# A change to a kernel

A Trainium2 kernel in Tile. Each change is traced through the code before it is run; then its result is given, and at the end why.

## The inputs

From the reference program:

~~~python
kernel_name = 'mk_adj_resnorm_d1_adj_512_9267eb'
def setup_inputs(seed: int = 0):
    np.random.seed(seed)
    _w = jnp.asarray
    def _rec_inputs():
        import jax
        import jax.numpy as jnp
        _gk = jax.random.key(seed)
        x = -0.0002928 + 1 * jax.random.normal(jax.random.fold_in(_gk, 1), (16, 1024, 512), jnp.float32)
        _w = (1.0 + jnp.arange(1024, dtype=jnp.float32)) ** -0.5
        _w = _w / _w.mean()
        _pij = jnp.clip(0.00390625 * _w[:, None] * _w[None, :], 0.0, 1.0)
        _a = jax.random.uniform(jax.random.fold_in(_gk, 2), (1024, 1024)) < _pij
        _af = _a.astype(jnp.float32)
        adj = _af
        return x, adj
    x, adj = _rec_inputs()
    def _L0_gnn_setup():
        import jax, jax.numpy as jnp
        import numpy as np
        B, N, D, H = (4, 2048, 512, 8)
        HD = D // H
        key = jax.random.key(seed)
        ks = jax.random.split(key, 10)
        x = jax.random.normal(ks[0], (B, N, D), dtype=jnp.float32)
        adj = (jax.random.uniform(ks[1], (N, N)) < 0.1).astype(jnp.float32)
        s = 1.0 / np.sqrt(D)
        Wq = jax.random.normal(ks[2], (D, D), dtype=jnp.float32) * s
        Wk = jax.random.normal(ks[3], (D, D), dtype=jnp.float32) * s
        Wv = jax.random.normal(ks[4], (D, D), dtype=jnp.float32) * s
        Wo = jax.random.normal(ks[5], (D, D), dtype=jnp.float32) * s
        bq = jnp.zeros((D,), jnp.float32)
        bk = jnp.zeros((D,), jnp.float32)
        bv = jnp.zeros((D,), jnp.float32)
        bo = jnp.zeros((D,), jnp.float32)
        return {'x': x, 'adj': adj, 'Wq': Wq, 'bq': bq, 'Wk': Wk, 'bk': bk, 'Wv': Wv, 'bv': bv, 'Wo': Wo, 'bo': bo}
    _L0_gnn_all = _L0_gnn_setup()
    _L0_gnn_in = {k: v for k, v in _L0_gnn_all.items() if k in ('Wq', 'bq', 'Wk', 'bk', 'Wv', 'bv', 'Wo', 'bo', )}
    del _L0_gnn_all
    return {
        "x": x,
        "adj": adj,
        "L0_gnn_Wq": _L0_gnn_in["Wq"],
        "L0_gnn_bq": _L0_gnn_in["bq"],
        "L0_gnn_Wk": _L0_gnn_in["Wk"],
        "L0_gnn_bk": _L0_gnn_in["bk"],
        "L0_gnn_Wv": _L0_gnn_in["Wv"],
        "L0_gnn_bv": _L0_gnn_in["bv"],
        "L0_gnn_Wo": _L0_gnn_in["Wo"],
        "L0_gnn_bo": _L0_gnn_in["bo"],
    }
~~~

## The kernel

This version passes the check below. Parts that the changes do not touch are left out, as marked.

~~~python
from contextlib import ExitStack
import concourse.bass as bass
import concourse.tile as tile
from concourse import mybir
from concourse.bass import ds, ts
from concourse.bass_types import dram_disjoint_views
from concourse.masks import make_identity
from concourse._compat import with_exitstack
F32 = mybir.dt.float32
BF16 = mybir.dt.bfloat16
I32 = mybir.dt.int32
AF = mybir.ActivationFunctionType
OP = mybir.AluOpType
AX = mybir.AxisListType
HEADS = 8
EPS = 1e-5
NEG = 1e9
LIMIT = 31.0
RANGE = 1e-25, 1e25
OWN = (2, 1, 2, 3, 4, 5, 5, 7)
BLOCKS = (0, 0, 0, 0, 0, 0, 1, 5)
DEGREE = (8, 8, 8, 8, 8, 8, 16, 80)
AHEAD = 8
KG_BUFS, Q_BUFS, QT_BUFS, PV_BUFS, Y_BUFS = 8, 5, 3, 5, 6
NO_ROW = 65536.0
LONE, ONE_KEY, ONE_KEY_AT = 64, 1, (7, 4)
LAZY = 2
SPILL = range(102, 112)
AHEAD_LAST = 11
ROWS = 3
EARLY = 13
FIRST = 11
LEAD_IN = 39
FRONT_BY = -14
SEGMENT = 64
TOP = 8
ADJ_AT = {-36: (0,), -35: (1, 2), -34: (3, 4), -33: (5,), -32: (6, 7)}
CHECKS_AT = -27
BIAS_AT = -8
REST_FROM = {7: -24, 6: -9}
PRODUCT = 0.86
SUM = 0.87
TRANSPOSE = 0.44
LEAD_SHARE = 3.3
START_SHARE = 2.0
LAST_SHARE = 3.0
P = 128
def tile_general(tc, ident, W, wk, wv, bias_qk, bo_bc, x, adj, out):
    nc = tc.nc
    B, N, D = x.shape
    HD = D // HEADS
    NPAIR = D // P
    NT = N // P
    HALF = N // 2
    scale = 1.0 / HD ** 0.5
    with tc.tile_pool(name="gwork", bufs=1) as work, tc.tile_pool(name="gsmall", bufs=2) as small, \
            tc.tile_pool(name="gpsum", bufs=1, space=bass.MemoryType.PSUM) as psum:
        W = dict(W)
        for name, w in (("k", wk), ("v", wv)):
            W[name] = work.tile([P, NPAIR, D], F32, name=f"g_w{name}")
            nc.sync.dma_start(W[name], w.rearrange("(c p) e -> p c e", p=P))
        neg_half = work.tile([P, 1], F32, name="g_neg_half")
        nc.gpsimd.memset(neg_half, -0.5)
        with tc.For_i(0, B, 1) as b:
            xs = work.tile([P, NT, D], F32, name="g_x")
            nc.sync.dma_start(xs, x[ds(b, 1), :, :].rearrange("o (t p) d -> p (o t) d", p=P))
            xT = work.tile([P, NPAIR, N], F32, name="g_xT")
            for c in range(NPAIR):
                p = psum.tile([P, 2, HALF], F32, tag="g_big", name=f"g_pxT_{c}", bufs=3)
                for t in range(NT):
                    nc.tensor.transpose(p[:, t // 4, ts(t % 4, P)], xs[:, t, ts(c, P)], ident)
                nc.vector.tensor_copy(xT[:, c, :], p.rearrange("p a n -> p (a n)"))
            v = work.tile([P, NT, D], F32, name="g_v")
            for t in range(NT):
                p = psum.tile([P, 2, HALF], F32, tag="g_big", name=f"g_pv_{t}", bufs=3)
                for c in range(NPAIR):
                    nc.tensor.matmul(p[:, 0, :], xT[:, c, ts(t, P)], W["v"][:, c, :], start=(c == 0), stop=(c == NPAIR - 1))
                nc.scalar.copy(v[:, t, :], p[:, 0, :])
            oT = work.tile([P, NPAIR, N], F32, name="g_oT")
            for hp in range(NPAIR):
                qk = []
                for i, name in enumerate("qk"):
                    p = psum.tile([P, 2, HALF], F32, tag="g_big", name=f"g_p{name}_{hp}", bufs=3)
                    for c in range(NPAIR):
                        for n in range(2):
                            nc.tensor.matmul(
                                p[:, n, :], W[name][:, c, ts(hp, P)], xT[:, c, ts(n, HALF)],
                                start=(c == 0), stop=(c == NPAIR - 1),
                            )
                    s = work.tile([P, N], F32, tag=f"g_{name}T", name=f"g_{name}T_{hp}")
                    k = i * NPAIR + hp
                    nc.vector.tensor_scalar(
                        s, p.rearrange("p a n -> p (a n)"), bias_qk[:, k:k + 1], scale if i == 0 else 1.0,
                        op0=OP.add, op1=OP.mult,
                    )
                    qk.append(s)
                q, k = qk
                for qt in range(NT):
                    m = work.tile([P, N], F32, tag="g_m", name=f"g_m_{hp}_{qt}", bufs=2)
                    nc.sync.dma_start(m, adj[ds(qt * P, P), :])
                    nc.gpsimd.tensor_scalar(m, m, -1.0, NEG, op0=OP.add, op1=OP.mult)
                    av = psum.tile([P, P], F32, tag="g_av", name=f"g_av_{hp}_{qt}")
                    for h in range(2):
                        sc = psum.tile([P, 2, HALF], F32, tag="g_big", name=f"g_sc_{hp}_{qt}_{h}", bufs=3)
                        for n in range(2):
                            nc.tensor.matmul(
                                sc[:, n, :], q[ts(h, HD), ts(qt, P)], k[ts(h, HD), ts(n, HALF)], start=True, stop=True
                            )
                        e = work.tile([P, N], F32, tag="g_e", name=f"g_e_{hp}_{qt}_{h}", bufs=2)
                        st = small.tile([P, 3], F32, name="g_st")
# ... lines 111 to 117 left out
                        pt = psum.tile([P, 2, HALF], F32, tag="g_big", name=f"g_pt_{hp}_{qt}_{h}", bufs=3)
                        for t in range(NT):
                            nc.tensor.transpose(pt[:, t // 4, ts(t % 4, P)], e[:, ts(t, P)], ident)
                        eT = work.tile([P, NT, P], F32, tag="g_eT", name=f"g_eT_{hp}_{qt}_{h}", bufs=2)
# ... lines 122 to 128 left out
            for t in range(NT):
                p = psum.tile([P, 2, HALF], F32, tag="g_big", name=f"g_po_{t}", bufs=3)
# ... lines 131 to 135 left out
                stats = small.tile([P, nc.vector.BN_STATS_DIM], F32, name="g_stats")
                mv = small.tile([P, nc.vector.BN_AGGR_DIM], F32, name="g_mv")
                nc.vector.bn_stats(stats, y)
                nc.vector.bn_aggr(mv, stats)
                rstd = small.tile([P, 1], F32, name="g_rstd")
# ... lines 141 to 159 left out
):
    nc = tc.nc
    B, N, D = x.shape
    HD = D // HEADS
    NPAIR = D // P
    NT = N // P
    HALF = N // 2
# ... lines 167 to 169 left out
    NS = sum(BLOCKS)
    NB = NS + sum(OWN)
    first = [sum(BLOCKS[:t]) for t in range(NT)]
    SHORT = [t for t in range(NT) if not BLOCKS[t]]
    SHORT_KEYS = max(OWN[t] for t in SHORT)
# ... lines 175 to 177 left out
        own.append(own[-1] + (OWN[t - 1] if t > len(SHORT) else SHORT_KEYS))
    NK = own[-1] + OWN[-1]
    NBT = NB - OWN[ONE_KEY]
    assert OWN[ONE_KEY] == 1 and BLOCKS[ONE_KEY] == 0
    const = ctx.enter_context(tc.tile_pool(name="const", bufs=1))
    ident = const.tile([P, P], F32, name="ident")
    make_identity(nc, ident)
    W = {}
    for name in "qo":
        W[name] = const.tile([P, NPAIR, D], F32, name=f"w{name}")
    bias_qk = const.tile([P, 2 * NPAIR], F32, name="bias_qk")
    bo_bc = const.tile([P, D], F32, name="bo_bc")
    flag = const.tile([1, 1], I32, name="flag")
    def broadcast(t, v):
        nc.scalar.dma_start(t, bass.AP(tensor=v.tensor, offset=v.offset, ap=[[0, P], [1, D]]))
    def load_w(t, w):
        nc.scalar.dma_start(t, w.rearrange("(c p) e -> p c e", p=P))
    with ExitStack() as main:
        one = main.enter_context(tc.tile_pool(name="one", bufs=1))
        work = main.enter_context(tc.tile_pool(name="work", bufs=1))
        small = main.enter_context(tc.tile_pool(name="small", bufs=4))
        psum = main.enter_context(tc.tile_pool(name="psum", bufs=1, space=bass.MemoryType.PSUM))
        dram = main.enter_context(tc.tile_pool(name="dram", bufs=1, space=bass.MemoryType.DRAM))
        def fill_psum(name):
            return psum.tile([P, HALF], F32, tag="fill", name=name, bufs=4)
        neg_half = one.tile([P, 1], F32, name="neg_half")
        nc.gpsimd.memset(neg_half, -0.5)
        neg_one = one.tile([P, 1], F32, name="neg_one")
        nc.gpsimd.memset(neg_one, -1.0)
        mean = one.tile([P, 1], F32, name="mean")
        nc.gpsimd.memset(mean, 1.0 / N)
        SPAN = N
        place = one.tile([P, SPAN], F32, name="place")
        nc.gpsimd.iota(place, pattern=[[1, SPAN]], base=1, channel_multiplier=0, allow_small_or_imprecise_dtypes=True)
        placed = one.tile([P, max(BLOCKS)], F32, name="placed")
        nc.gpsimd.iota(placed, pattern=[[P, max(BLOCKS)]], base=1, channel_multiplier=1, allow_small_or_imprecise_dtypes=True)
        query = one.tile([P, NT], F32, name="query")
        nc.gpsimd.iota(query, pattern=[[P, NT]], base=0, channel_multiplier=1, allow_small_or_imprecise_dtypes=True)
        before = one.tile([P, P], F32, name="before")
        bq_bc = one.tile([P, D], F32, name="bq_bc")
        bk_norm = one.tile([P, 1], F32, name="bk_norm")
        B11, B21, B22, T1, T2, T3, T4 = (
            work.tile([P, 2, D], F32, tag=name, name=name, bufs=1) for name in ("b11", "b21", "b22", "t1", "t2", "t3", "t4")
        )
        B12 = [None]
        sums = one.tile([P, NS, P], F32, name="sums")
        key_row = one.tile([P, NS + NK], I32, name="key_row")
        query_row, query_row0 = (one.tile([P, NS], I32, name=name) for name in ("query_row", "query_row0"))
        absent = one.tile([P, NK], F32, name="absent")
        check = one.tile([P, 2 * NT + 2], F32, name="check")
        lone = one.tile([P, 1], F32, name="lone")
        lone_norm = one.tile([P, B], F32, name="lone_norm")
        ends = one.tile([P, 2, B], F32, name="ends")
        asked, ranked = (one.tile([P, NT, 2 + TOP], F32, name=name) for name in ("asked", "ranked"))
        key, rank = (one.tile([P, NT], F32, name=name) for name in ("key", "rank"))
        rank_row, asked_row = (one.tile([P, NT], I32, name=name) for name in ("rank_row", "asked_row"))
        ADJ = []
        gmax = one.tile([P, B], F32, name="gmax")
        kv_rows = [dram.tile([N + 1, 2 * D], F32, name=f"kv_rows_{i}") for i in range(ROWS)]
        q_rows = [dram.tile([N, D], F32, name=f"q_rows_{i}") for i in range(ROWS)]
        order = dram.tile([N, 2 + TOP], F32, name="order")
        kv_views = [dram_disjoint_views(rows, NT) for rows in kv_rows]
        order_views = dram_disjoint_views(order, NT)
        out_views = dram_disjoint_views(out, B * NT)
        x_rows = x.rearrange("b n d -> (b n) d")
        spill = [dram.tile([P, D], F32, name=f"spill_{i}") for i in range(len(SPILL))]
        residual = [dram.tile([P, D], F32, name=f"residual_{i}") for i in range(B * NT - SPILL[0])]
        zeros = work.tile([P, D + HEADS], F32, tag="pv0", name="zeros", bufs=3)
        nc.gpsimd.memset(zeros, 0.0)
        bias_rows = work.tile([2 * NPAIR, D + HEADS], F32, tag="pv0", name="bias_rows", bufs=3)[:, 0:P]
        bv_rows = work.tile([NPAIR, D + HEADS], F32, tag="pv0", name="bv_rows", bufs=3)[:, 0:P]
        def loads():
            load_w(W["q"], wq)
            broadcast(bq_bc, bq)
            nc.vector.tensor_scalar(bq_bc, bq_bc, scale, None, op0=OP.mult)
            yield
            B12[0] = work.tile([P, 2, D], F32, tag="kv", name="b12", bufs=5)
            load_w(B11, wk[0:HD2, :])
            load_w(B21, wk[HD2:D, :])
            load_w(B12[0], wv[0:HD2, :])
            load_w(B22, wv[HD2:D, :])
            for _ in range(5):
                yield
            load_w(W["o"], wo)
            for i in range(ROWS):
                nc.scalar.dma_start(kv_rows[i][N:N + 1, 0:D], zeros[0:1, 0:D])
                if i:
                    nc.scalar.dma_start(q_rows[i][ds(ONE_KEY * P, P), :], zeros[:, 0:D])
            nc.vector.tensor_scalar(before, place[:, 0:P], -1.0, query[:, 0:1], op0=OP.add, op1=OP.is_gt)
            yield
            nc.vector.tensor_tensor(T1, B12[0], B11, op=OP.subtract)
            nc.vector.tensor_tensor(T2, B22, T1, op=OP.subtract)
            combined.append(True)
            yield
            nc.vector.tensor_tensor(T3, B22, B12[0], op=OP.subtract)
            nc.vector.tensor_tensor(T4, B21, T2, op=OP.subtract)
            yield
            broadcast(bo_bc, bo)
            nc.scalar.dma_start(bias_rows[0:NPAIR, :], bq.rearrange("(c p) -> c p", p=P))
            nc.scalar.dma_start(bias_rows[NPAIR:, :], bk.rearrange("(c p) -> c p", p=P))
            nc.scalar.dma_start(bv_rows, bv.rearrange("(c p) -> c p", p=P))
        def bias_setup():
            bk_bc = work.tile([P, D], F32, tag="y", name="bk_bc", bufs=Y_BUFS)
            broadcast(bk_bc, bk)
            yield
            n4 = small.tile([P, NPAIR], F32, name="bk_norms", bufs=1)
            nc.vector.tensor_tensor(bk_bc, bk_bc, bk_bc, op=OP.mult)
            nc.vector.tensor_reduce(n4, bk_bc.rearrange("p (h d) -> p h d", d=P), axis=AX.X, op=OP.add)
            nc.vector.tensor_reduce(bk_norm, n4, axis=AX.X, op=OP.max)
            yield
            pb = fill_psum("pb")
            nc.tensor.transpose(pb[:, 0:2 * NPAIR], bias_rows, ident[:2 * NPAIR, :2 * NPAIR])
            nc.tensor.transpose(pb[:, 2 * NPAIR:3 * NPAIR], bv_rows, ident[:NPAIR, :NPAIR])
            yield
            nc.vector.tensor_copy(bias_qk, pb[:, 0:2 * NPAIR])
            bv_col = one.tile([P, NPAIR], F32, name="bv_col")
            nc.vector.tensor_copy(bv_col, pb[:, 2 * NPAIR:3 * NPAIR])
            bvb = work.tile([P, NPAIR, P], F32, tag="y", name="bvb", bufs=Y_BUFS)
            nc.vector.tensor_copy(bvb, bv_col[:, :, None].to_broadcast([P, NPAIR, P]))
            yield
            pb = fill_psum("pb3")
            for c in range(NPAIR):
                nc.tensor.matmul(pb, bvb[:, c, :], W["o"][:, c, :], start=(c == 0), stop=(c == NPAIR - 1))
            yield
            nc.vector.tensor_tensor(bo_bc, pb, bo_bc, op=OP.add)
        now, plan, rest, urgent, known, waiting, combined = [0], {}, {}, [], [], [], []
        def later(k, fn):
            plan.setdefault(now[0] + k, []).append(fn)
        def later_last(k, fn):
            rest.setdefault(now[0] + k, []).append(fn)
        def most(t, scratch, copied):
            nc.vector.tensor_tensor(scratch, ADJ[t], place, op=OP.mult)
            nc.vector.max(out=asked[:, t, 2:], in_=scratch)
            nc.scalar.activation(copied, ADJ[t], AF.Copy, accum_out=asked[:, t, 1:2])
        def ranks():
            yield
            for t in range(NT):
                ADJ.append(work.tile([P, N], F32, tag="kvg", name=f"adj_{t}", bufs=KG_BUFS))
                nc.gpsimd.dma_start(ADJ[t], adj[ds(t * P, P), :])
            nc.gpsimd.dma_start(order.rearrange("(p t) c -> p (t c)", p=P), zeros[:, 0:(2 + TOP) * NT])
            nc.vector.tensor_copy(asked[:, :, 0], query)
            keys, row = (work.tile([P, N], F32, tag="kv", name=name, bufs=5) for name in ("keys", "key_of"))
            while now[0] <= max(ADJ_AT):
                for t in ADJ_AT.get(now[0], ()):
                    most(t, keys, row)
                yield
            nc.vector.scalar_tensor_tensor(key, asked[:, :, 1], float(N), query, op0=OP.mult, op1=OP.add)
            nc.vector.tensor_copy(keys.rearrange("p (t q) -> p t q", t=NT), key[:, :, None].to_broadcast([P, NT, P]))
            yield
            pk = [fill_psum(f"pkeys_{i}") for i in range(2)]
            for t in range(NT):
                nc.tensor.matmul(pk[t // 4][:, ts(t % 4, P)], keys[:, ts(t, P)], ident, start=True, stop=True)
            for i in range(2):
                nc.scalar.copy(row[:, ts(i, HALF)], pk[i])
            yield
            def scatter(t):
                nc.gpsimd.indirect_dma_start(
                    out=order_views[t], out_offset=bass.IndirectOffsetOnAxis(ap=rank_row[:, t:t + 1], axis=0),
                    in_=asked[:, t, :], in_offset=None,
                )
            for t in range(NT):
                nc.vector.scalar_tensor_tensor(
                    keys, row, key[:, t:t + 1], place[:, 0:1].to_broadcast([P, N]), op0=OP.is_lt, op1=OP.min, accum_out=rank[:, t:t + 1]
                )
                if t:
                    nc.vector.tensor_copy(rank_row[:, t - 1:t], rank[:, t - 1:t])
                    scatter(t - 1)
                if t % 3 == 2:
                    yield
            nc.vector.tensor_copy(rank_row[:, NT - 1:NT], rank[:, NT - 1:NT])
            scatter(NT - 1)
            yield
            nc.sync.dma_start(ranked[:, 2:, :], order[2 * P:, :].rearrange("(t p) c -> p t c", p=P))
            nc.sync.dma_start(ranked[0:LONE, 0, :], order[0:LONE, :])
            nc.sync.dma_start(ranked[LONE:, 0, :], order[LONE + P:2 * P, :])
            nc.sync.dma_start(ranked[:, ONE_KEY, :], order[LONE:LONE + P, :])
            yield
            yield
            nc.vector.tensor_copy(asked_row, ranked[:, :, 0])
            known.append(True)
            nc.vector.tensor_scalar(lone, ranked[:, 0, 1:2], 0.0, None, op0=OP.is_le)
            nc.vector.tensor_scalar(check[:, 2 * NT:2 * NT + 1], ranked[:, 1, 1:2], 0.0, None, op0=OP.is_le)
            short = len(SHORT)
            off = small.tile([P, NT, 1], F32, name="no_key", bufs=1)
            nc.vector.tensor_scalar(off, ranked[:, :, 2:3], 0.0, N + 1.0, op0=OP.is_le, op1=OP.mult)
            nc.vector.tensor_tensor(ranked[:, :, 2:3], ranked[:, :, 2:3], off, op=OP.add)
            nc.vector.tensor_scalar(ranked[:, :, 2:], ranked[:, :, 2:], -1.0, None, op0=OP.add)
            yield
            for tiles, K in ((slice(0, short), SHORT_KEYS), *((slice(t, t + 1), OWN[t]) for t in range(short, NT))):
                n = tiles.stop - tiles.start
                rows, at = ranked[:, tiles, 2:2 + K], own[tiles.start]
                missing = absent[:, at:at + n * K].rearrange("p (t k) -> p t k", t=n)
                nc.vector.tensor_scalar(missing, rows, 0.0, None, op0=OP.is_lt)
                nc.vector.scalar_tensor_tensor(
                    key_row[:, NS + at:NS + at + n * K].rearrange("p (t k) -> p t k", t=n), missing, NO_ROW, rows,
                    op0=OP.mult, op1=OP.max,
                )
            nc.vector.tensor_scalar(absent, absent, -NEG, None, op0=OP.mult)
            for t in SHORT:
                nc.vector.tensor_scalar(
                    check[:, NT + t:NT + t + 1], ranked[:, t, 1:2], -float(OWN[t]), 0.0, op0=OP.add, op1=OP.max
                )
            listed.update(SHORT)
        def checks():
            for t in range(NT):
                a = ADJ[t]
                nc.scalar.activation(a, a, AF.Square, bias=neg_one, scale=2.0)
                nc.scalar.activation(a, a, AF.Square, bias=neg_one, accum_out=check[:, t:t + 1])
                yield
        listed = set()
        def edges(t):
            nb, J, K = BLOCKS[t], DEGREE[t], OWN[t]
            tag, bufs = ("kvg", KG_BUFS) if J > 16 else ("kv", 5)
            v = work.tile([P, N], F32, tag=tag, name=f"codes_{t}", bufs=bufs)
            nc.gpsimd.indirect_dma_start(
                out=v, out_offset=None, in_=adj, in_offset=bass.IndirectOffsetOnAxis(ap=asked_row[:, t:t + 1], axis=0)
            )
            for _ in range(3):
                yield
            nc.vector.tensor_tensor(v, v, place, op=OP.mult)
            of = v[:, 0:nb * P]
            st = small.tile([P, 4], F32, name="est")
            deg, end, lim, off = (st[:, i:i + 1] for i in range(4))
            kl = small.tile([P, J + 3], F32, tag=f"kl{J}", name=f"kl_{t}", bufs=1)
            yield
            if J > SEGMENT:
                assert J <= N // SEGMENT * 16 <= D
                found = work.tile([P, D], F32, tag="o", name=f"found_{t}", bufs=2)[:, 0:N // SEGMENT * 16]
                for i in range(N // SEGMENT):
                    piece, top = v[:, ts(i, SEGMENT)], found[:, ts(i, 16)]
                    nc.vector.max(out=top[:, 0:8], in_=piece)
                    nc.vector.scalar_tensor_tensor(piece, piece, top[:, 7:8], piece, op0=OP.is_lt, op1=OP.mult)
                    nc.vector.max(out=top[:, 8:16], in_=piece)
                    if i % 4 == 3:
                        yield
                v = found
            for r in range(J // 8):
                nc.vector.max(out=kl[:, ts(r, 8)], in_=v)
                if r < J // 8 - 1:
                    nc.vector.scalar_tensor_tensor(
                        v, v, kl[:, r * 8 + 7:r * 8 + 8], v, op0=OP.is_lt, op1=OP.mult
                    )
                    if J <= SEGMENT or r % 3 == 2:
                        yield
            if J > SEGMENT:
                nc.vector.tensor_scalar(found[:, 0:J], kl[:, 0:J], 0.0, None, op0=OP.is_gt)
                nc.vector.tensor_reduce(st[:, 0:1], found[:, 0:J], axis=AX.X, op=OP.add)
                nc.vector.tensor_tensor(check[:, 2 * NT + 1:], ranked[:, t, 1:2], st[:, 0:1], op=OP.subtract)
            nc.vector.tensor_scalar(deg, ranked[:, t, 1:2], -float(K), 0.0, op0=OP.add, op1=OP.max)
            yield
            po = fill_psum(f"poff_{t}")
            nc.tensor.matmul(po[:, 0:1], before, deg, start=True, stop=True)
            yield
            nc.vector.tensor_copy(off, po[:, 0:1])
            nc.vector.tensor_scalar(kl[:, J:J + 1], po[:, 0:1], -float(K), None, op0=OP.add)
            nc.vector.tensor_copy(kl[:, J + 1:J + 2], ranked[:, t, 0:1])
            nc.vector.tensor_copy(kl[:, J + 2:J + 3], query[:, t:t + 1])
            nc.vector.tensor_tensor(end, off, deg, op=OP.add)
            nc.vector.tensor_scalar(lim, end, -float(nb * P), 0.0, op0=OP.add, op1=OP.max)
            nc.vector.scalar_tensor_tensor(
                check[:, NT + t:NT + t + 1], deg, float(K - J), lim, op0=OP.add, op1=OP.max
            )
            o, span = of, place[:, 0:nb * P]
            nc.vector.tensor_scalar(o, span, off, None, op0=OP.is_gt)
            nc.vector.scalar_tensor_tensor(o, span, end, o, op0=OP.is_le, op1=OP.mult)
            yield
            step = min(nb, HALF // (J + 3))
            assert step * J <= D
            for i0 in range(0, nb, step):
                n = min(step, nb - i0)
                g0 = first[t] + i0
                pg = fill_psum(f"pe_{t}_{i0}")
                g = pg[:, 0:n * (J + 3)].rearrange("p (n j) -> p n j", n=n)
                for i in range(n):
                    nc.tensor.matmul(g[:, i, :], of[:, ts(i0 + i, P)], kl, start=True, stop=True)
                yield
                e = small.tile([P, 2, n], F32, tag=f"ee{n}", name=f"ee_{t}_{i0}", bufs=1)
                m = work.tile([P, D], F32, tag="qk", name=f"em_{t}_{i0}", bufs=2)[:, 0:n * J].rearrange("p (n j) -> p n j", n=n)
                nc.vector.tensor_tensor(e[:, 0, :], placed[:, i0:i0 + n], g[:, :, J], op=OP.subtract)
                nc.vector.tensor_tensor(
                    m, place[:, None, 0:J].to_broadcast([P, n, J]), e[:, 0, :, None].to_broadcast([P, n, J]),
                    op=OP.is_equal,
                )
                nc.vector.tensor_tensor(m, g[:, :, 0:J], m, op=OP.mult)
                nc.vector.tensor_reduce(e[:, 1, :], m, axis=AX.X, op=OP.add)
                nc.vector.tensor_scalar(e[:, 1, :], e[:, 1, :], -1.0, None, op0=OP.add)
                nc.vector.tensor_scalar(e[:, 0, :], e[:, 1, :], 0.0, NO_ROW, op0=OP.is_lt, op1=OP.mult)
                nc.vector.tensor_tensor(key_row[:, g0:g0 + n], e[:, 1, :], e[:, 0, :], op=OP.max)
                nc.vector.tensor_copy(query_row[:, g0:g0 + n], g[:, :, J + 2])
                nc.vector.tensor_copy(query_row0[:, g0:g0 + n], g[:, :, J + 1])
            for i0 in range(0, nb, 4):
                n = min(4, nb - i0)
                pt = fill_psum(f"pof_{t}_{i0}")
                for i in range(n):
                    nc.tensor.transpose(pt[:, ts(i, P)], of[:, ts(i0 + i, P)], ident)
                yield
                nc.scalar.copy(
                    sums[:, first[t] + i0:first[t] + i0 + n, :], pt[:, 0:n * P].rearrange("p (n q) -> p n q", n=n)
                )
            listed.add(t)
        X, XT, SX, KV, VSUM, NRM, Y, OT, PS = {}, {}, {}, {}, {}, {}, {}, {}, {}
        set_up = {}
        def load_x(b, t):
            if b < B:
                if b and not known:
                    waiting.append((b, t))
                    return
                X[b, t] = work.tile([P, D], F32, tag="x", name=f"x_{b}_{t}", bufs=3)
                if b:
                    gather_x(X[b, t], b, t)
                else:
                    nc.sync.dma_start(X[b, t], x[b, ds(t * P, P), :])
        def transpose_x(b, t):
            def pe():
                xs = X.pop((b, t))
                p = fill_psum(f"pxT_{b}_{t}")
                for c in range(NPAIR):
                    nc.tensor.transpose(p[:, ts(c, P)], xs[:, ts(c, P)], ident)
                def out():
                    XT[b, t] = work.tile([P, D], F32, tag="xT", name=f"xT_{b}_{t}", bufs=4)
                    nc.scalar.copy(XT[b, t], p)
                    n = b * NT + t + 3
                    if b * NT + t >= SPILL[0]:
                        nc.sync.dma_start(residual[b * NT + t - SPILL[0]], xs)
                        later(2, lambda: load_x(n // NT, n % NT))
                    else:
                        load_x(n // NT, n % NT)
                    if t % 2 and (b, t) != (0, 1):
                        later(1, combine)
                def combine():
                    s = [work.tile([P, HD2], F32, tag=f"s{i}", name=f"s{i}_{b}_{t}", bufs=1 + i // 4) for i in (1, 2, 3, 4)]
                    x0, x1 = XT[b, t - 1], XT[b, t]
                    nc.vector.tensor_tensor(s[0], x1[:, 0:HD2], x1[:, HD2:D], op=OP.add)
                    nc.vector.tensor_tensor(s[2], x0[:, 0:HD2], x1[:, 0:HD2], op=OP.subtract)
                    nc.vector.tensor_tensor(s[1], s[0], x0[:, 0:HD2], op=OP.subtract)
                    nc.vector.tensor_tensor(s[3], x0[:, HD2:D], s[1], op=OP.subtract)
                    SX[b, t // 2] = s
                later(1, out)
            return [(TRANSPOSE, pe, lambda: (b, t) in X)]
        def product(name, lhs, w, out):
            def unit(c):
                if c == 0:
                    PS[name] = fill_psum(name)
                p = PS[name]
                nc.tensor.matmul(p, lhs(c), w[:, c, :], start=(c == 0), stop=(c == NPAIR - 1))
                if c == NPAIR - 1:
                    del PS[name]
                    later(1, lambda: out(p))
            return [(PRODUCT, lambda c=c: unit(c), None) for c in range(NPAIR)]
        def squares(name, s, sums, scale=1.0):
            for h in range(NPAIR):
                sq = work.tile([P, P], F32, tag="sq", name=f"sq_{name}_{h}", bufs=2)
                nc.scalar.activation(sq, s[:, ts(h, P)], AF.Square, scale=scale, accum_out=sums[:, h:h + 1])
        def norm(b, t, k):
            if b not in NRM:
                NRM[b] = work.tile([P, NT, NPAIR], F32, tag="nrm", name=f"nrm_{b}", bufs=2)
            squares(f"k_{b}_{t}", k, NRM[b][:, t, :])
        def pair(b, j):
            tt = 2 * j, 2 * j + 1
            R = {}
            def new_kv(i):
                KV[b, tt[i]] = work.tile([P, 2 * D], F32, tag="kv", name=f"kv_{b}_{tt[i]}", bufs=5)
                return KV[b, tt[i]]
            def out_q(i, p):
                assert gathered[0] >= NBT * (b - ROWS + 1)
                tag, bufs = ("q", 2) if b or j else ("y", Y_BUFS)
                q = work.tile([P, D], F32, tag=tag, name=f"q_{b}_{tt[i]}", bufs=bufs)
                nc.vector.scalar_tensor_tensor(q, p, scale, bq_bc, op0=OP.mult, op1=OP.add)
                later(1, lambda: nc.sync.dma_start(q_rows[b % ROWS][ds(tt[i] * P, P), :], q))
            def out_k(i, p):
                kv = new_kv(i)
                nc.scalar.copy(kv[:, 0:D], p)
                later_last(1, lambda: norm(b, tt[i], kv[:, 0:D]))
            def out_v(i, p):
                nc.scalar.copy(KV[b, tt[i]][:, D:], p)
                send(i)
# ... lines 554 to 567 left out
            def add_v():
                kv = [KV.pop((b, t))[:, D:] for t in tt]
                if j == 0:
                    VSUM[b] = work.tile([P, D], F32, tag="vsum", name=f"vsum_{b}", bufs=1)
                    nc.vector.tensor_tensor(VSUM[b], kv[0], kv[1], op=OP.add)
                else:
                    for v in kv:
                        nc.vector.tensor_tensor(VSUM[b], VSUM[b], v, op=OP.add)
            def mean_pe():
                p = fill_psum(f"pm_{b}")
                nc.tensor.matmul(p[0:1, :], mean, VSUM.pop(b), start=True, stop=True)
                def out():
                    m = work.tile([1, D], F32, tag="q", name=f"mean_{b}", bufs=2)
                    nc.scalar.copy(m, p[0:1, :])
                    nc.sync.dma_start(kv_rows[b % ROWS][N:N + 1, D:], m)
                    set_up[b] = True
                    nc.vector.tensor_reduce(gmax[:, b:b + 1], NRM.pop(b), axis=AX.XY, op=OP.max)
                later(1, out)
            def lhs(i):
                return lambda c: XT[b, tt[i]][:, ts(c, P)]
# ... lines 588 to 594 left out
                def plain(i, name, top, bottom, out):
                    def unit(c):
                        if c == 0:
                            PS[name] = fill_psum(name)
                        w = top() if c < 2 else bottom
                        nc.tensor.matmul(PS[name], XT[b, tt[i]][:, ts(c, P)], w[:, c % 2, :], start=(c == 0), stop=(c == 3))
                        if c == 3:
                            p = PS.pop(name)
                            later(1, lambda: out(i, p))
                    return [(PRODUCT, lambda c=c: unit(c), None) for c in range(NPAIR)]
# ... lines 605 to 610 left out
            def a(i, h):
                return XT[b, tt[i]][:, ts(h, HD2)]
            def unit(bank, left, right, first, after, need):
                def pe():
                    if first:
                        R[bank] = fill_psum(f"p{bank}_{b}_{j}") if bank[0] == "p" else psum.tile(
                            [P, HALF], F32, tag=bank, name=f"{bank}_{b}_{j}", bufs=1
                        )
                    l = left()
                    for c in range(2):
                        nc.tensor.matmul(
                            R[bank], l[:, ts(c, P)], right[:, c, :], start=(first and c == 0), stop=(c == 1),
                            skip_group_check=True,
                        )
                    later(1, after)
                return [(2 * PRODUCT, pe, lambda: (need is None or need in R) and (b, j) in SX and bool(combined))]
            def temp(name):
                R[name] = work.tile([P, D], F32, tag=name, name=f"{name}_{b}_{j}", bufs=1)
                return R[name]
            def out_e():
                nc.scalar.copy(temp("e"), R["x"])
            def out_w():
                nc.vector.tensor_tensor(temp("w"), R["p6"], R["e"], op=OP.add)
            def out_g():
                nc.vector.tensor_tensor(temp("g"), R["p7"], R["w"], op=OP.add)
            def out_k1():
                kv = KV[b, tt[1]]
                nc.vector.tensor_tensor(kv[:, 0:D], R["p4"], R["g"], op=OP.add)
                send(1)
                later_last(1, lambda: norm(b, tt[1], kv[:, 0:D]))
            def out_v1():
                nc.vector.tensor_tensor(new_kv(1)[:, D:], R["z"], R["g"], op=OP.add)
                R["v1"] = True
            def out_v0():
                nc.vector.tensor_tensor(KV[b, tt[0]][:, D:], R["z"], R["w"], op=OP.add)
                send(0)
            def s(i):
                return lambda: SX[b, j][i - 1]
# ... lines 649 to 661 left out
        def gather_x(y, b, t):
            nc.gpsimd.indirect_dma_start(
                out=y, out_offset=None, in_=x_rows,
                in_offset=bass.IndirectOffsetOnAxis(ap=asked_row[:, t:t + 1], axis=0), element_offset=b * N * D,
            )
        def load_y(b, t, k=None):
            if k is None:
                Y[b, t] = work.tile([P, D], F32, tag="y", name=f"y_{b}_{t}", bufs=Y_BUFS)
            else:
                Y[b, t] = work.tile([P, 2, D], F32, tag=f"t{k % 4 + 1}", name=f"y_{b}_{t}", bufs=1)[:, 0, :]
            loaded[b, t] = now[0]
            if b * NT + t >= SPILL[0]:
                nc.sync.dma_start(Y[b, t], residual[b * NT + t - SPILL[0]])
            else:
                gather_x(Y[b, t], b, t)
        def reload(b, t, k):
            OT[b, t] = work.tile([P, D], F32, tag="ewg"[k % 3], name=f"oTs_{b}_{t}", bufs=1)
            nc.sync.dma_start(OT[b, t], spill[b * NT + t - SPILL[0]])
            load_y(b, t, k)
            later(2, lambda: done.append((b, t)))
        def finish(b, t):
            biased = not fronts and now[0] < total
            if now[0] >= total:
                nc.vector.tensor_tensor(Y[b, t], Y[b, t], bo_bc, op=OP.add)
            fronts_then = bool(fronts)
            def out(p):
                OT.pop((b, t))
                y = Y[b, t]
                single = fronts or now[0] > total + 3
                if single:
                    st = small.tile([P, 5], F32, name="stats", bufs=6)
                else:
                    second = bool(half)
                    if not second:
                        half.append([small.tile([P, 2, 5], F32, name="stats_2", bufs=3)])
# ... lines 697 to 703 left out
                def spread():
                    sq = work.tile([P, D], F32, tag="ysq", name=f"ysq_{b}_{t}", bufs=1)
                    nc.scalar.activation(sq, y, AF.Square, bias=st[:, 0:1], scale=-float(D), accum_out=st[:, 2:3])
                def variance():
                    nc.vector.tensor_scalar(st[:, 2:3], st[:, 2:3], 1.0 / D ** 3, EPS, op0=OP.mult, op1=OP.add)
                def power():
                    nc.gpsimd.tensor_tensor(st[:, 3:4], st[:, 2:3], neg_half, op=OP.pow)
                def shift():
                    nc.vector.scalar_tensor_tensor(
                        st[:, 4:5], st[:, 0:1], -1.0 / D, st[:, 3:4], op0=OP.mult, op1=OP.mult
                    )
                def norm_out():
                    nc.scalar.activation(y, y, AF.Identity, bias=st[:, 4:5], scale=st[:, 3:4])
                    later(2, store)
                def store():
                    nc.gpsimd.indirect_dma_start(
                        out=out_rows[b, t], out_offset=bass.IndirectOffsetOnAxis(ap=asked_row[:, t:t + 1], axis=0),
                        in_=y, in_offset=None, element_offset=b * N * D,
                    )
                    del Y[b, t]
# ... lines 724 to 733 left out
                    def powers():
                        nc.gpsimd.tensor_tensor(
                            st2[:, :, 3:4], st2[:, :, 2:3], neg_half[:, :, None].to_broadcast([P, 2, 1]), op=OP.pow
                        )
                    def shifts():
                        mate_shift()
                        shift()
# ... lines 741 to 748 left out
                    def alone():
                        if half and half[0] is mine:
                            half.pop()
                            power()
                            later(2, shift)
                            later_last(3, norm_out)
# ... lines 755 to 757 left out
                def bias():
                    nc.tensor.matmul(
                        PS[f"po_{b}_{t}"], ident[:, 0:1].to_broadcast([P, P]), bo_bc, start=False, stop=False
                    )
# ... lines 762 to 765 left out
        def gather_q(q, b, rows):
            nc.gpsimd.indirect_dma_start(
                out=q, out_offset=None, in_=q_rows[b % ROWS], in_offset=bass.IndirectOffsetOnAxis(ap=rows, axis=0)
            )
        def gather(n):
            b, t, i = blocks[n]
            assert i < OWN[t] or t in listed
            if (t, i) == (ONE_KEY_AT[0], 0):
                g = NS + own[ONE_KEY]
                V1[b] = work.tile([P, D], F32, tag="qt", name=f"v1_{b}", bufs=Q_BUFS)
# ... lines 776 to 779 left out
            if i == 0:
                tag, bufs = ("qs", QT_BUFS) if fronts or t % 2 else ("x", 3)
                QT[b, t] = work.tile([P, D], F32, tag=tag, name=f"qt_{b}_{t}", bufs=bufs)
# ... lines 783 to 788 left out
            else:
                g = first[t] + i - OWN[t]
                tag, bufs = ("qt", Q_BUFS) if fronts or i % 2 else ("xT", 4)
                QG[n] = work.tile([P, D], F32, tag=tag, name=f"qg_{n}", bufs=bufs)
                gather_q(QG[n], b, (query_row if b else query_row0)[:, g:g + 1])
            tag, bufs = ("kvg", KG_BUFS) if fronts or n % 5 % 2 == 0 else ("kv", 5)
            KG[n] = work.tile([P, 2 * D], F32, tag=tag, name=f"kvg_{n}", bufs=bufs)
            nc.gpsimd.indirect_dma_start(
# ... lines 797 to 800 left out
        S = {}
        QK = {}
        def products(n):
            b, t, i = blocks[n]
            if t == 0 and i == 0:
                norms = small.tile([P, NPAIR], F32, tag="lone", name=f"lone_{b}", bufs=1)
                later_last(0, lambda q=QT[b, t]: squares(f"q_{b}", q, norms, lone))
                later(2, lambda: nc.vector.tensor_reduce(lone_norm[:, b:b + 1], norms, axis=AX.X, op=OP.max))
            if i < OWN[t]:
                q = QT[b, t] if i < OWN[t] - 1 else QT.pop((b, t))
            else:
                q = QG.pop(n)
            QK[n] = work.tile([P, D], F32, tag="qk", name=f"qk_{n}", bufs=2)
            nc.vector.tensor_tensor(QK[n], q, KG[n][:, 0:D], op=OP.mult)
        def scores(n):
            S[n] = small.tile([P, HEADS], F32, tag="s", name=f"s_{n}", bufs=4)
            nc.vector.tensor_reduce(S[n], QK.pop(n).rearrange("p (h d) -> p h d", d=HD), axis=AX.X, op=OP.add)
        def exponentials(n):
            b, t, i = blocks[n]
            if i == 0:
                PV[n] = work.tile([P, D + HEADS], F32, tag="pv0", name=f"pv_{n}", bufs=3)
            else:
                PV[n] = work.tile([P, D + HEADS], F32, tag="pv", name=f"pv_{n}", bufs=PV_BUFS)
            bias = absent[:, own[t] + i:own[t] + i + 1] if i < OWN[t] else 0.0
            nc.scalar.activation(PV[n][:, D:], S.pop(n), AF.Exp, bias=bias)
        def by_act(n):
            b, t, i = blocks[n]
            return 0 < i < OWN[t] or n < total - NBT and (n % 2 == 0 or n < NBT // 2)
        def weigh(n):
            v, pv = KG.pop(n), PV[n]
            if by_act(n):
                for h in range(HEADS):
                    nc.scalar.activation(
                        pv[:, ts(h, HD)], v[:, ds(D + h * HD, HD)], AF.Copy, scale=pv[:, D + h:D + h + 1]
                    )
                return
            nc.vector.tensor_tensor(
                pv[:, 0:D].rearrange("p (h d) -> p h d", d=HD),
                v[:, D:].rearrange("p (h d) -> p h d", d=HD),
                pv[:, D:, None].to_broadcast([P, HEADS, HD]), op=OP.mult,
            )
        def add_own(n):
            b, t, i = blocks[n]
            pv = PV.pop(n)
            if i == 0:
                PV[b, t] = pv
            else:
                nc.vector.tensor_tensor(PV[b, t], PV[b, t], pv, op=OP.add)
        def add_up(n):
            b, t, i = blocks[n]
            i -= OWN[t]
            if i == 0:
                PSUM[b, t] = psum.tile([P, 2, HALF], F32, tag="sum", name=f"sum_{b}_{t}", bufs=1)
            m, pv = sums[:, first[t] + i, :], PV.pop(n)
            kw = dict(start=(i == 0), stop=(i == BLOCKS[t] - 1))
            nc.tensor.matmul(PSUM[b, t][:, 0, 0:HD2], m, pv[:, 0:HD2], **kw)
            nc.tensor.matmul(PSUM[b, t][:, 1, 0:HD2 + HEADS], m, pv[:, HD2:], **kw)
        def normalise(b, t):
            pv = PV.pop((b, t))
            o = work.tile([P, D], F32, tag="o", name=f"o_{b}_{t}", bufs=2)
            if t == 0:
                RDEN[b] = small.tile([P, NT - 1, HEADS], F32, tag="rden", name=f"rden_{b}", bufs=1)
            r = RDEN[b][:, t - (t > ONE_KEY), :]
            if BLOCKS[t]:
                s = PSUM.pop((b, t))
                nc.vector.tensor_tensor(r, s[:, 1, HD2:HD2 + HEADS], pv[:, D:], op=OP.add)
                nc.vector.tensor_tensor(
                    o.rearrange("p (a d) -> p a d", a=2), s[:, :, 0:HD2], pv[:, 0:D].rearrange("p (a d) -> p a d", a=2),
# ... lines 869 to 874 left out
            nc.vector.tensor_tensor(
                o.rearrange("p (h d) -> p h d", d=HD), pv[:, 0:D].rearrange("p (h d) -> p h d", d=HD),
                r[:, :, None].to_broadcast([P, HEADS, HD]), op=OP.mult,
            )
            turn(b, t, o)
# ... lines 880 to 883 left out
        def turn(b, t, o):
            def transpose():
# ... lines 886 to 888 left out
                def out():
                    OT[b, t] = work.tile([P, D], F32, tag="oT", name=f"oT_{b}_{t}", bufs=LAZY + 2)
                    nc.scalar.copy(OT[b, t], p)
                    if b * NT + t in SPILL:
                        later(1, lambda: nc.sync.dma_start(spill[b * NT + t - SPILL[0]], OT.pop((b, t))))
                        spilled.append((b, t))
                    else:
                        later(1, lambda: done.append((b, t)))
# ... lines 897 to 900 left out
        def guard():
            g = small.tile([P, 4], F32, name="g", bufs=1)
# ... lines 903 to 910 left out
            m = small.tile([4, 1], F32, name="gm", bufs=1)
# ... lines 912 to 916 left out
            r = small.tile([1, 10], F32, name="r", bufs=1)
# ... lines 918 to 929 left out
            nc.vector.tensor_tensor(r[:, 6:7], r[:, 4:5], r[:, 8:9], op=OP.mult)
            while now[0] <= total:
                yield
            g = small.tile([P, 4], F32, name="gr", bufs=1)
# ... lines 934 to 947 left out
        def load_of(n):
            b, t, i = blocks[n]
            had = 2.0 + (not by_act(min(n + 1, total - 1))) + (0 < i < OWN[t])
            if i == 0:
                had += 3.0 if BLOCKS[blocks[n - 1][1]] else 1.3
            return had
        def paced(share, n):
            b0 = min(n // NBT, B - 1) * NBT
            return share * load_of(n) * NBT / sum(load_of(m) for m in range(b0, b0 + NBT)) if n < total else share
        prep = {}
        for t, n in REST_FROM.items():
            prep.setdefault(n, []).append(edges(t))
        prep.setdefault(BIAS_AT, []).append(bias_setup())
        prep.setdefault(CHECKS_AT, []).append(checks())
        preps = [loads(), ranks()]
        prep.setdefault((B - 1) * NBT, []).append(guard())
        with tc.manual_schedule():
# ... lines 965 to 969 left out
            batch_time = fronts_time / B
            finishing, last_finish, reloads, last_reload = [], -LEAD_IN, 0, 0
            fronts_end = (B - 1) * NBT - 12
            credit = 0.0
            for t in range(3):
                load_x(0, t)
            n = -LEAD_IN
            while n < total or plan or rest or urgent or done or finishing or spilled or not guarded:
                now[0] = n
                if n < 0:
                    share = START_SHARE if n > FRONT_BY else LEAD_SHARE if n > -LEAD_IN else TRANSPOSE * 1.5
                elif n >= SPILL[0] // NT * NBT + NBT:
                    share = sum(u[0] for u in fronts) / max(fronts_end - n, 1) + NS * SUM / NBT if fronts else LAST_SHARE
# ... lines 983 to 989 left out
                if 0 <= n + 4 < total:
                    products(n + 4)
                while gathered[0] < min(n + (AHEAD if fronts else AHEAD_LAST) + 1, total) and blocks[gathered[0]][0] in set_up:
                    gather(gathered[0])
                    gathered[0] += 1
# ... lines 995 to 1021 left out
                first_unit = True
                while credit > 0 or urgent:
                    if urgent and not (first_unit and fronts):
                        urgent.pop(0)()
# ... lines 1026 to 1048 left out
                credit = min(credit, 2 * share)
                while known and waiting:
                    load_x(*waiting.pop(0))
                preps += prep.pop(n, [])
# ... lines 1053 to 1059 left out
_INS = ['x', 'adj', 'L0_gnn_Wq', 'L0_gnn_bq', 'L0_gnn_Wk', 'L0_gnn_bk', 'L0_gnn_Wv', 'L0_gnn_bv', 'L0_gnn_Wo', 'L0_gnn_bo']
_OUTS = [((16, 1024, 512), 'float32')]
def kernel(**inputs):
# ... lines 1063 to 1069 left out
    for name in _INS:
        a = _np.ascontiguousarray(inputs[name])
        arrays[f"in_{name}_dram"] = a
        args.append(nc.dram_tensor(f"in_{name}_dram", a.shape, _mybir.dt.from_np(a.dtype), kind="ExternalInput").ap())
    for i, (shape, dtype) in enumerate(_OUTS):
        dt = _mybir.dt.from_np(_np.dtype(dtype))
        args.append(nc.dram_tensor(f"out_{i}_dram", shape, dt, kind="ExternalOutput").ap())
# ... lines 1077 to 1082 left out
~~~

## The check

Each version is built for the chip and then run in the instruction-level simulator with its race detector on. The run must end, and the outputs must be finite and agree with the reference within bounds. A version can fail by a data race, a semaphore race, a deadlock, NaN or inf, wrong values, a read of memory that it has not written, or a refusal by the build. The simulator fills memory that was never written with NaN and refuses most reads of bytes that still belong to an earlier tile. Tile gives a tile its slot at its first write; tiles of one tag take their slots in the order in which the code first writes them, while other ready work may be reordered; a deadlock over slots is found when the kernel is built. The race detector takes semaphore waits and drains, with what follows from them, as order. Queue order serves between TensorE's matmuls and transposes, except in the row-tile case below; on another engine it does not order a compute instruction's write after an earlier compute instruction's read, whatever the distance. It also counts as data races, when nothing orders them, two engines on one PSUM bank and 32-partition quadrant, reads included; two matmuls from different row tiles of one tiling mode into one bank and quadrant; and two Pool instructions in which different Q7 cores both read or both write the same 16 partitions, the cores being counted from each operand's start partition. A wait on an engine's compute instruction covers its earlier compute instructions. Most reads of SBUF or PSUM bytes last written under another tensor's name are refused, padding included.

## Change 1, to the kernel above

~~~diff
--- before.py
+++ after.py
@@ -30,14 +30,15 @@
 ROWS = 3
 EARLY = 13
 FIRST = 11
-LEAD_IN = 39
-FRONT_BY = -14
+LEAD_IN = 35
+FRONT_BY = -10
 SEGMENT = 64
 TOP = 8
-ADJ_AT = {-36: (0,), -35: (1, 2), -34: (3, 4), -33: (5,), -32: (6, 7)}
-CHECKS_AT = -27
-BIAS_AT = -8
-REST_FROM = {7: -24, 6: -9}
+ADJ_AT = {-32: (0,), -31: (1, 2), -30: (3, 4), -29: (5,), -28: (6, 7)}
+CHECKS_AT = -23
+BIAS_AT = 0
+REST_FROM = {7: -20, 6: -1}
+REST_ON = -3
 PRODUCT = 0.86
 SUM = 0.87
 TRANSPOSE = 0.44
@@ -280,6 +281,7 @@
             bk_bc = work.tile([P, D], F32, tag="y", name="bk_bc", bufs=Y_BUFS)
             broadcast(bk_bc, bk)
             yield
+            yield
             n4 = small.tile([P, NPAIR], F32, name="bk_norms", bufs=1)
             nc.vector.tensor_tensor(bk_bc, bk_bc, bk_bc, op=OP.mult)
             nc.vector.tensor_reduce(n4, bk_bc.rearrange("p (h d) -> p h d", d=P), axis=AX.X, op=OP.add)
@@ -294,6 +296,7 @@
             nc.vector.tensor_copy(bv_col, pb[:, 2 * NPAIR:3 * NPAIR])
             bvb = work.tile([P, NPAIR, P], F32, tag="y", name="bvb", bufs=Y_BUFS)
             nc.vector.tensor_copy(bvb, bv_col[:, :, None].to_broadcast([P, NPAIR, P]))
+            yield
             yield
             pb = fill_psum("pb3")
             for c in range(NPAIR):
@@ -395,14 +398,13 @@
             for _ in range(3):
                 yield
             nc.vector.tensor_tensor(v, v, place, op=OP.mult)
-            of = v[:, 0:nb * P]
             st = small.tile([P, 4], F32, name="est")
             deg, end, lim, off = (st[:, i:i + 1] for i in range(4))
             kl = small.tile([P, J + 3], F32, tag=f"kl{J}", name=f"kl_{t}", bufs=1)
             yield
             if J > SEGMENT:
                 assert J <= N // SEGMENT * 16 <= D
-                found = work.tile([P, D], F32, tag="o", name=f"found_{t}", bufs=2)[:, 0:N // SEGMENT * 16]
+                found = work.tile([P, D], F32, tag="y", name=f"found_{t}", bufs=Y_BUFS)[:, 0:N // SEGMENT * 16]
                 for i in range(N // SEGMENT):
                     piece, top = v[:, ts(i, SEGMENT)], found[:, ts(i, 16)]
                     nc.vector.max(out=top[:, 0:8], in_=piece)
@@ -411,6 +413,8 @@
                     if i % 4 == 3:
                         yield
                 v = found
+                while now[0] < REST_ON:
+                    yield
             for r in range(J // 8):
                 nc.vector.max(out=kl[:, ts(r, 8)], in_=v)
                 if r < J // 8 - 1:
@@ -425,6 +429,7 @@
                 nc.vector.tensor_tensor(check[:, 2 * NT + 1:], ranked[:, t, 1:2], st[:, 0:1], op=OP.subtract)
             nc.vector.tensor_scalar(deg, ranked[:, t, 1:2], -float(K), 0.0, op0=OP.add, op1=OP.max)
             yield
+            yield
             po = fill_psum(f"poff_{t}")
             nc.tensor.matmul(po[:, 0:1], before, deg, start=True, stop=True)
             yield
@@ -437,9 +442,14 @@
             nc.vector.scalar_tensor_tensor(
                 check[:, NT + t:NT + t + 1], deg, float(K - J), lim, op0=OP.add, op1=OP.max
             )
+            if nb > 1:
+                of = work.tile([P, 2 * D], F32, tag="kvg", name=f"of_{t}", bufs=KG_BUFS)[:, 0:nb * P]
+            else:
+                of = one.tile([P, P], F32, name=f"of_{t}")
             o, span = of, place[:, 0:nb * P]
             nc.vector.tensor_scalar(o, span, off, None, op0=OP.is_gt)
             nc.vector.scalar_tensor_tensor(o, span, end, o, op0=OP.is_le, op1=OP.mult)
+            yield
             yield
             step = min(nb, HALF // (J + 3))
             assert step * J <= D
~~~

### Trace

1. The diff, hunk by hunk.
- Constants: `LEAD_IN` 39→35, `FRONT_BY` −14→−10, `ADJ_AT` and `CHECKS_AT` move by +4, `BIAS_AT` −8→0, `edges(7)` starts at −20 (+4), `edges(6)` at −1 (+8), new `REST_ON = -3`.
- `bias_setup`: two extra yields; tiles `bk_bc`, `bvb` (tag `y`, 6 slots), `pb`, `pb3` (tag `fill`, 4 slots), reads of `bias_rows`, `bv_rows` (tag `pv0`, 3 slots).
- `edges`: `of = v[:, 0:nb * P]` removed.
- `found` moves from tag `o` (2 slots) to tag `y` (6 slots).
- `edges(7)` pauses until step −3 after the segment search.
- One yield before `poff`.
- `of` becomes a new tile: tag `kvg` for t=7 (nb=5), pool `one` for t=6 (nb=1); one more yield.

2. Early shift. Every early event moves by +4 together with the loop start: `ranks` begins at −35, `most` runs −32..−28, the rank scatter and `ranked` loads follow at about −26..−21, and `asked_row` is written at about −20. `edges(7)` reads `asked_row[:, 7:8]` from −20. The gap between these is the same as before (−24 against a start of −39). `checks` overwrites `ADJ[t]` from −23, after `most` has read all eight at −28. Order of program text holds.

3. Who writes the new `of`? `nc.vector.tensor_scalar(o, span, off, None, op0=OP.is_gt)` writes all of `[:, 0:nb * P]`: 640 columns for t=7, 128 for t=6. The matmuls `of[:, ts(i0 + i, P)]` and transposes read blocks 0..4, or block 0. All reads lie inside written columns. Both are SBUF fp32 tiles, legal for VectorE and TensorE. The `kvg` tile is `[P, 2 * D]`, 4096 bytes, the existing slot size; `of_6` adds 512 bytes per partition.

4. `found` on tag `y`. Written by `max` in 16 pieces of 16 columns = 256 columns, at about −16..−13; last read at about step 0. It holds one of 6 `y` slots. Other `y` tiles then: `q_0_0`, `q_0_1` (read by a store one step later), `bk_bc`, `bvb`, and `y_0_t` from later steps. The readers of `found` are on VectorE, with no slot wait. Six slots suffice.

5. Timing of `edges(7)`, one advance per step. Resume at −3; `r` runs 0..9, yields after r=2, 5, 8: steps −3, −2, −1, then r=9 and `deg` at 0. Two yields, `poff` matmul at 2, `of_7` written at 3, two yields, then `step = min(5, 512 // 83) = 5`: matmuls at 5, `key_row` columns at 6, transposes 6..7, `listed.add(7)` at about 8. Counts may be one step off, since the advance of `preps` is left out.

6. `edges(6)`: gather at −1, multiply at 2, `max` at 3 and 4, `poff` at 6, `of_6` at 7, `listed.add(6)` at about 11.

7. Does `assert i < OWN[t] or t in listed` hold? NBT = 6 + 29 − 1 = 34. The construction of `blocks` is left out. If tiles run in order 0, 2, 3, …: tile 6 starts at 2+2+3+4+5 = 16, its extra block is n=21, gathered at step 21 − 8 = 13, after 11. Tile 7 starts at 22, extras from 29, gathered at 21, after 8. Under that order the assertion is met with two steps to spare.

8. `of_7` on tag `kvg`. `KG[n]` takes `kvg` for each gather, 9 blocks ahead, 8 slots. At step 3 `of_7` is first written between `KG[10]` or `KG[11]` and the next. It needs the release of an earlier `kvg` tile, about `KG[3]`, whose last reader is `weigh(3)`. `products(n + 4)` ran at −1. If `weigh(3)` sits later in the same step on ScalarE (`by_act` true for n < 17), it depends on `exponentials(3)` and `scores(3)`, the latter issued before step 3 if it follows `products` by one or two steps. `weigh(3)` writes `PV[3]`, so the question passes to the `pv` and `pv0` tags.

9. Tag `pv0`, 3 slots: `zeros`, `bias_rows`, `bv_rows` fill all three at the start. `zeros` is released after the early DMAs in `loads` and `ranks`. `bias_rows` and `bv_rows` are last read by `nc.tensor.transpose(pb[...], bias_rows, ...)` in `bias_setup`. Before the change that was at about −6, ahead of every `PV`. Now: broadcast at 0, idle at 1, squares at 2, transposes at 3.

10. `exponentials(n)` with `i == 0` takes `pv0`: n=0 (tile 0), n=2 (tile 2), n=4 (tile 3) under the order of step 7. `PV[0]` takes the slot of `zeros`. `PV[2]` needs either the slot of `bias_rows`/`bv_rows` or the release of `PV[0]` by `normalise(0, 0)`. `exponentials(2)` falls between `products(2)` at step −2 and `weigh(2)`, so at about step 0 or 1, before the transposes at step 3 in program order. `PV[4]` follows at step 2 or 3.

11. Can that wait close a cycle? ScalarE stops at `exponentials(2)`, since under `tc.manual_schedule()` each engine issues its instructions in the order written. The transposes at step 3 need a `fill` slot for `pb` and stand behind the TensorE work of steps 0..3. That work includes `product` units, `transpose_x` and the `poff_7` matmul, each taking `fill_psum` tiles among 4 slots. Those of `transpose_x` are freed by `nc.scalar.copy(XT[b, t], p)`, issued one step later on ScalarE, behind `exponentials(2)`. With the pace set by `START_SHARE` and `paced`, three steps hold several `fill` tiles; a tile read by ScalarE after the blocked instruction stays live. Once four such are held, or a unit needs `XT` copied by ScalarE after the block, TensorE stops before `pb`. Cycle: ScalarE waits for a `pv0` slot, the slot waits for TensorE, TensorE waits for ScalarE.

12. The other exit, release of `PV[0]`: `normalise(0, 0)` needs `add_own(1)`, which needs `weigh(1)` on ScalarE. If `weigh(1)` is issued after `exponentials(2)`, as the stage offsets suggest (exponentials ahead of weigh), it sits behind the blocked instruction and the exit is shut. The loop lines 983–989 and 995–1021 with those offsets are left out, and the code runs under `tc.manual_schedule()`, which keeps each engine's instructions in the order written.

13. `bo_bc` is updated at about step 7; `finish` reads it after the first `normalise` and `turn`, in lines left out. `bias_qk` and `bk_norm` are read only in `guard` and `tile_general`, far later.

14. Weighing. No unwritten read and no new unordered access appears: Tile tracks all new tiles. The printed lines show two `pv0` slots held until step 3, while `PV[0]`, `PV[2]` and `PV[4]` ask for them from about step −1, and `of_7` adds pressure on `kvg`. The cycle of step 11 depends on unseen offsets but is the likeliest first failure, found at build. The forecast is a deadlock over `pv0` slots; a pass remains possible if TensorE reaches the transposes without needing ScalarE work behind `exponentials(2)`.

Verdict before the run: it deadlocks (chance of passing: 35 in 100).

### Result

The version deadlocked.

~~~text
DeadlockException: Deadlock detected!
Tile pv_2_969 (needed by I-970, InstActivation from kernel.py::835) is waiting for a slot of tag 'pv0' of pool 'work' (bufs=3); all of that tag's slots are held by bias_rows_165, bv_rows_166, pv_0_905.
Tile kvg_9_1055 (needed by I-1058, InstDMACopy from kernel.py::806) is waiting for a slot of tag 'kvg' of pool 'work' (bufs=8); all of that tag's slots are held by kvg_1_826, kvg_2_834, kvg_3_838, kvg_4_874, kvg_5_909, kvg_6_936, kvg_7_977, kvg_8_1015.
If the tiles on a line above must be live at the same time, raise bufs= for their tag or give some of them another tag.
  line 1087, in kernel: with _tile.TileContext(nc) as tc:
~~~

## Trying a fix

Steps 10 and 11 found it: `pv_2` is refused because `bias_rows`, `bv_rows` and `pv_0` hold the 3 `pv0` slots, `BIAS_AT = 0` delaying the transposes. The `kvg_9` line follows, with `kvg_1` unreleased. Tag `y` can hold both row tiles without new space.

~~~diff
--- before.py
+++ after.py
@@ -246,6 +246,6 @@
         zeros = work.tile([P, D + HEADS], F32, tag="pv0", name="zeros", bufs=3)
         nc.gpsimd.memset(zeros, 0.0)
-        bias_rows = work.tile([2 * NPAIR, D + HEADS], F32, tag="pv0", name="bias_rows", bufs=3)[:, 0:P]
-        bv_rows = work.tile([NPAIR, D + HEADS], F32, tag="pv0", name="bv_rows", bufs=3)[:, 0:P]
+        bias_rows = work.tile([2 * NPAIR, D], F32, tag="y", name="bias_rows", bufs=Y_BUFS)[:, 0:P]
+        bv_rows = work.tile([NPAIR, D], F32, tag="y", name="bv_rows", bufs=Y_BUFS)[:, 0:P]
         def loads():
             load_w(W["q"], wq)
~~~

Only `zeros` and the `pv_` tiles now share `pv0`, so `pv_2` no longer waits for late transposes. The six `y` slots hold `bias_rows`, `bv_rows`, `found_7` and `bk_bc` near step 0, with two left for the first `y_` tiles; `q_0_0` and `q_0_1` are likely stored earlier. No tag grows. The remaining risks are an early third `y_` tile in left-out scheduling, and `of_7` taking one of eight `kvg` slots at about step 3. Chance of passing: 68 in 100.

The patched version passed the check.

The pass confirms that moving both row tiles off `pv0` clears the deadlock; it does not test the guess about left-out scheduling for `q_0_0`, `q_0_1` or a third `y_` tile, and the patched version was not run on a chip. The patch cures the fault for the check and keeps every line of the change. It gives up two of six `y` slots until the transposes in `bias_setup`.

## Why change 1 failed

The rule comes from the message and the code: a tile needs a free slot of its tag, and a slot returns only after its holder's last access, here a read. It decides the case where that reader stands, in program order, behind the tile that waits and, with each engine's order kept by `tc.manual_schedule()`, depends on work behind that tile's first write.

Before the change, `BIAS_AT = -8` put the two transposes into `pb` at about step −6, which protected these lines: both borrowed slots were due back before the main loop filled the tag again.

On a chip. The build stops while the instructions are being ordered, so no program exists and nothing reaches a chip.

The trace in hindsight. The forecast was right. Steps 9 and 10 decided it: two `pv0` slots stay taken until about step 3.

Step 8 is false in "9 blocks ahead": with `AHEAD = 8` the last block gathered at step n is n + 8. Steps 10 and 14 likely place the `pv_` tiles too late. If one block is gathered per step here, the tile numbers in the message put `exponentials(2)` at about step −1, not 0 or 1, and `exponentials(0)` at about step −3, not −1.

Steps 7, 10, 12 and 13 rested on left-out lines. The message bears out that a tile starts at block 2, and it fits step 12. It lists no `fill` wait, so step 11's case of four held slots is unsupported; its other branch stays likely. The added pressure on `kvg` from `of_7` in step 14 was not the fault: that tile is not among the holders and remains in the patched version, which passes. Step 14's doubt is settled: TensorE did not reach the transposes in time to free a slot.

To carry over. When a change delays a set-up stage, list the tiles that it reads last and the tags that they borrow. Count those tiles, together with the main-loop tiles of that tag first written before the new read and not yet released, against `bufs`.
